# A change to a kernel

A Trainium2 kernel in Tile. Each change is traced through the code before it is run; then its result is given, and at the end why.

## The inputs

From the reference program:

~~~python
kernel_name = 'mk_adaln_ffn_d2_seqx_r4_bd91c2'
~~~

The reference program's inputs, by name, type and shape:

~~~text
x: float32 [128, 64, 1024]
cond_128: float32 [128, 128]
fside_S_0: float32 [64]
L0_cond_W0: float32 [128, 128]
L0_cond_b0: float32 [128]
L0_cond_W1: float32 [128, 128]
L0_cond_b1: float32 [128]
L0_cond_W2: float32 [128, 8]
L0_cond_b2: float32 [8]
L0_cond_weight: float32 [8, 64, 64, 1]
L0_cond_bias_k: float32 [8, 64]
L0_ffn_W_base: float32 [1024, 1024]
L0_ffn_b_base: float32 [1024]
L0_ffn_W_gate: float32 [8, 1024]
L0_ffn_W_thr: float32 [1, 1024]
L0_ffn_b_thr: float32 [1]
L0_ffn_A: float32 [8, 16, 1024]
L0_ffn_B: float32 [8, 1024, 16]
L1_cond_weight: float32 [64, 16, 9]
L1_cond_c_weight: float32 [64, 128]
L1_ffn_gate_w: float32 [8, 1024]
L1_ffn_base_w: float32 [1024, 1024]
L1_ffn_base_b: float32 [1024]
L1_ffn_lora_A: float32 [8, 16, 1024]
L1_ffn_lora_B: float32 [8, 1024, 16]
~~~

## The kernel

This version passes the check below.

~~~python
from contextlib import ExitStack
import concourse.bass as bass
import concourse.tile as tile
from concourse import mybir
from concourse.masks import make_identity
from concourse._compat import with_exitstack
F32 = mybir.dt.float32
FR = mybir.dt.float32r
U32 = mybir.dt.uint32
AF = mybir.ActivationFunctionType
ALU = mybir.AluOpType
AX = mybir.AxisListType
PSUM = bass.MemoryType.PSUM
DRAM = bass.MemoryType.DRAM
P = 128
H = 1024
KC = H // P
KH = KC // 2
NBLK = 64
NSUP = NBLK // 2
E = 8
ER = 128
NG = ER + 10
CUT = {
    "a": (290, ((NG, 0, 152), (0, 152, 442)), 0),
    "b": (292, ((0, 442, 732), (0, 732, H)), 580),
}
NR = 292
NCOL = 2 * 290 + 2 * 292
PIECE = 98
LPIECE = 97
@with_exitstack
def two_layers(
    ctx: ExitStack,
    tc: tile.TileContext,
    x: bass.AP,
    chain: bass.AP,
    rows: bass.AP,
    mixwb: bass.AP,
    w0a: bass.AP,
    w0b: bass.AP,
    bias0: bass.AP,
    lb0: bass.AP,
    toep: bass.AP,
    w1a: bass.AP,
    w1b: bass.AP,
    bias1: bass.AP,
    lb1: bass.AP,
    out: bass.AP,
):
    nc = tc.nc
    const = ctx.enter_context(tc.tile_pool(name="const", bufs=1))
    dram = ctx.enter_context(tc.tile_pool(name="dram", bufs=1, space=DRAM))
    wa_pool = ctx.enter_context(tc.tile_pool(name="wa", bufs=1))
    xin = ctx.enter_context(tc.tile_pool(name="xin", bufs=2))
    half = ctx.enter_context(tc.tile_pool(name="half", bufs=1))
    small = ctx.enter_context(tc.tile_pool(name="small", bufs=2))
    res = ctx.enter_context(tc.tile_pool(name="res", bufs=2))
    ps_m = ctx.enter_context(tc.tile_pool(name="ps_m", bufs=2, space=PSUM))
    ps_c = ctx.enter_context(tc.tile_pool(name="ps_c", bufs=6, space=PSUM))
    def psm(name):
        return ps_m.tile([P, 512], F32, name=name, tag="m")
    def psc(name):
        return ps_c.tile([P, 512], F32, name=name, tag="c")
    start = tc.tile_pool(name="start", bufs=1)
    startup = start.__enter__()
    warm = startup.tile([P, 512], mybir.dt.bfloat16, name="warm")
    nc.vector.memset(warm, 0.0)
    hot = startup.tile([P, 1], F32, name="hot")
    nc.scalar.activation(hot, warm[:, 0:1], AF.Gelu)
    chain_sb = startup.tile([P, 3 * P + E + 64 + 2], F32, name="chain_sb")
    nc.sync.dma_start(out=chain_sb, in_=chain)
    mixwb_sb = startup.tile([P, 64 * 65], F32, name="mixwb_sb")
    nc.gpsimd.memset(mixwb_sb[:, 0 : 32 * 65], 0.0)
    nc.vector.memset(mixwb_sb[:, 32 * 65 :], 0.0)
    for q in range(4):
        nc.sync.dma_start(out=mixwb_sb[0:E, q * 1040 : (q + 1) * 1040], in_=mixwb[:, q * 1040 : (q + 1) * 1040])
    attT = startup.tile([P, P], F32, name="attT")
    nc.vector.memset(attT, 0.0)
    rows_sb = startup.tile([P, E + 64], F32, name="rows_sb")
    nc.scalar.dma_start(out=rows_sb, in_=rows[0 : E + 64].partition_broadcast(P))
    bthr_sb = const.tile([P, 1], F32, name="bthr_sb")
    nc.scalar.dma_start(out=bthr_sb, in_=rows[E + 64 :].partition_broadcast(P))
    cond_sb, cW0_sb, cW1_sb, cW2_sb, cwT_sb, cb0_sb, cb1_sb = (
        chain_sb[:, c0:c1]
        for c0, c1 in (
            (0, P), (P, 2 * P), (2 * P, 3 * P), (3 * P, 3 * P + E), (3 * P + E, 3 * P + E + 64),
            (3 * P + E + 64, 3 * P + E + 65), (3 * P + E + 65, 3 * P + E + 66),
        )
    )
    cb2_sb, fs_sb = rows_sb[:, 0:E], rows_sb[:, E : E + 64]
    mixw_sb, mixb_sb = mixwb_sb[:, 0 : 64 * 64], mixwb_sb[:, 64 * 64 :]
    ident = const.tile([P, P], F32, name="ident")
    make_identity(nc, ident)
    iota = const.tile([P, E], F32, name="iota")
    nc.gpsimd.iota(iota, pattern=[[1, E]], base=0, channel_multiplier=0, allow_small_or_imprecise_dtypes=True)
    diag = const.tile([P, 8, P], F32, name="diag", tag="toep")
    nc.gpsimd.memset(diag[:, 0:4], 0.0)
    nbthr = const.tile([P, 1], F32, name="nbthr")
    nc.vector.tensor_scalar_mul(nbthr, bthr_sb, -1.0)
    def xtile(name, slot):
        return xin.tile([P, 8 * (P + 1)], F32, name=name, tag=f"x{slot}")
    def load_x(i):
        t = xtile(f"x_{i}", i // 2 % 2)
        nc.sync.dma_start(out=t[:, 0:H], in_=x[i])
        return t[:, 0:H]
    def split(t, raw, c):
        nc.scalar.copy(t[:, 0, c], raw)
        nc.vector.tensor_sub(t[:, 1, c], raw, t[:, 0, c].bitcast(F32))
    class Weights:
        SUMS = {5: (0, 1), 6: (3, 5), 7: (3, 0), 4: (2, 6)}
        def __init__(self, src, layer, g):
            self.src, self.layer, self.g = src, layer, g
            self.n = CUT[g][0]
            self.w = {}
            self.raw = {}
        def __getitem__(self, p):
            return self.w[p]
        def alloc(self, pool, ps=range(1, 8)):
            for p in ps:
                self.w[p] = pool.tile(
                    [P, 2, KH, self.n], FR, name=f"w{self.layer}{self.g}{p}", tag=f"w{self.g}{p}"
                )
        def load(self, ks, room, q0=0):
            nq = room.shape[2]
            for i, k in enumerate(ks):
                nc.sync.dma_start(out=room[:, i], in_=self.src[k][:, q0 : q0 + nq])
            for q in range(nq):
                self.raw[(1, 0, 3, 2)[q0 + q], ks] = room[:, :, q]
        def sum(self, p, ks, room=None, eng=nc.gpsimd):
            a, b = self.SUMS[p]
            if room is None:
                room = self.raw[a if p == 4 else b, ks]
            eng.tensor_sub(room, self.raw[a, ks], self.raw[b, ks])
            self.raw[p, ks] = room
        def move(self, p, ks, room):
            nc.scalar.copy(room, self.raw[p, ks])
            self.raw[p, ks] = room
        def split(self, p, ks):
            split(self.w[p], self.raw[p, ks], slice(ks[0], ks[-1] + 1))
    class Lora:
        def __init__(self, src, name):
            self.src, self.name = src, name
        def alloc(self):
            self.t = const.tile([P, 2, NCOL], FR, name=self.name, tag="lora")
        def load(self):
            self.alloc()
            for g in "ab":
                n, _, off = CUT[g]
                for d in range(2):
                    c = slice(off + d * n, off + d * n + n)
                    r = res.tile([P, NR], F32, name=f"{self.name}{off}_{d}", tag="c11", bufs=2)
                    nc.sync.dma_start(out=r[:, 0:n], in_=self.src[:, c])
                    split(self.t, r[:, 0:n], c)
    class Ahead:
        def __init__(self):
            self.room = diag[:, 4:8].rearrange("p k c -> p (k c)")
            self.w = {
                (g, p): dram.tile([P, 2, KH * CUT[g][0]], F32, name=f"wd{g}{p}") for g in "ab" for p in range(1, 8)
            }
            self.lora = dram.tile([P, 2, NCOL], F32, name="lorad")
            self.steps = self.all()
        def slot(self, i, m=PIECE, k=1):
            v = self.room[:, i * PIECE : (i + k) * PIECE]
            return v[:, 0:m] if k == 1 else v.rearrange("p (k c) -> p k c", k=k)[:, :, 0:m]
        def split(self, s, dst, c0, m):
            hi, lo = self.slot(3, m), self.slot(4, m)
            nc.vector.tensor_copy(hi.bitcast(FR), s)
            nc.vector.tensor_sub(lo.bitcast(FR), s, hi)
            nc.sync.dma_start(out=dst[:, :, c0 : c0 + m], in_=self.slot(3, m, 2))
        def all(self):
            for g, src in (("a", w1a), ("b", w1b)):
                width = KH * CUT[g][0]
                for u in range(src.shape[0]):
                    c0 = u * PIECE
                    m = min(PIECE, width - c0)
                    s0, s1, s2 = (self.slot(i, m) for i in range(3))
                    def split(p, s):
                        self.split(s, self.w[g, p], c0, m)
                    nc.sync.dma_start(out=self.slot(0, m, 3), in_=src[u][:, 0:3, 0:m])
                    yield
                    split(1, s0)
                    nc.gpsimd.tensor_sub(s0, s1, s0)
                    yield
                    split(5, s0)
                    nc.gpsimd.tensor_sub(s1, s2, s1)
                    nc.gpsimd.tensor_sub(s0, s2, s0)
                    yield
                    split(3, s2)
                    nc.sync.dma_start(out=s2, in_=src[u][:, 3, 0:m])
                    yield
                    split(7, s1)
                    yield
                    split(6, s0)
                    yield
                    split(2, s2)
                    nc.gpsimd.tensor_sub(s0, s2, s0)
                    yield
                    split(4, s0)
            for u in range(0, NCOL, 3 * LPIECE):
                nc.sync.dma_start(
                    out=self.slot(0, LPIECE, 3), in_=lb1[:, u : u + 3 * LPIECE].rearrange("p (k c) -> p k c", k=3)
                )
                for i in range(3):
                    yield
                    self.split(self.slot(i, LPIECE), self.lora, u + i * LPIECE, LPIECE)
        def step(self):
            next(self.steps, None)
        def fetch(self, W, pool, p):
            W.alloc(pool, (p,))
            nc.gpsimd.dma_start(out=W[p], in_=self.w[W.g, p].rearrange("p h (k c) -> p h k c", k=KH))
        def fetch_lora(self, B):
            B.alloc()
            nc.gpsimd.dma_start(out=B.t, in_=self.lora)
    def bias_row(src, name):
        t = const.tile([P, H], F32, name=name, tag="bias")
        nc.scalar.dma_start(out=t, in_=src.partition_broadcast(P))
        return t
    order = tc.manual_schedule()
    order.__enter__()
    def spin(name, n):
        t = psc(name)
        for _ in range(n):
            nc.tensor.matmul(t, lhsT=warm[:, 0:P], rhs=warm, start=True, stop=True)
    W0a = Weights(w0a, 0, "a")
    W0b = Weights(w0b, 0, "b")
    W1a = Weights(w1a, 1, "a")
    W1b = Weights(w1b, 1, "b")
    W0a.alloc(wa_pool)
    K01, K23 = (0, 1), (2, 3)
    for ks in (K01, K23):
        W0a.load(ks, startup.tile([P, 2, 4, W0a.n], F32, name=f"st0a{ks[0]}"))
    xs = {t: load_x(t) for t in (1, 0)}
    queue = [(p, ks) for p in (1, 2, 3, 6, 7, 5, 4) for ks in (K01, K23)]
    def fill(n):
        for _ in range(min(n, len(queue))):
            W0a.split(*queue.pop(0))
    spin("spin0", 8)
    hid = psm("hid0")
    nc.tensor.matmul(hid[:, 0:P], lhsT=cW0_sb, rhs=cond_sb, start=True, stop=True)
    h1 = startup.tile([P, P], F32, name="h1")
    nc.scalar.activation(h1, hid[:, 0:P], AF.Gelu, bias=cb0_sb)
    spin("spin1", 1)
    hid = psm("hid1")
    nc.tensor.matmul(hid[:, 0:P], lhsT=cW1_sb, rhs=h1, start=True, stop=True)
    h2 = startup.tile([P, P], F32, name="h2")
    nc.scalar.activation(h2, hid[:, 0:P], AF.Gelu, bias=cb1_sb)
    nc.scalar.activation(hot, h2[:, 0:1], AF.Exp)
    spin("spin2", 1)
    lg_ps = psm("lg_ps")
    nc.tensor.matmul(lg_ps[:, 0:E], lhsT=h2, rhs=cW2_sb, start=True, stop=True)
    spin("spin3", 6)
    lg = startup.tile([P, E], F32, name="lg")
    nc.vector.tensor_add(lg, lg_ps[:, 0:E], cb2_sb)
    nmx = startup.tile([P, 1], F32, name="nmx0")
    nc.vector.tensor_reduce(nmx, lg, AX.X, ALU.max, negate=True)
    fill(1)
    att = startup.tile([P, E], F32, name="att")
    asum = startup.tile([P, 1], F32, name="asum")
    nc.scalar.activation(att, lg, AF.Exp, bias=nmx, accum_out=asum)
    arec = startup.tile([P, 1], F32, name="arec")
    nc.vector.reciprocal(arec, asum)
    nc.vector.tensor_scalar_mul(att, att, arec)
    fill(1)
    at_ps = psm("at_ps")
    nc.tensor.transpose(at_ps[0:E, 0:P], att, ident)
    nc.vector.tensor_copy(attT[0:E], at_ps[0:E, 0:P])
    spin("spin4", 2)
    ab_ps = psm("ab_ps")
    nc.tensor.matmul(ab_ps[:, 0:64], lhsT=attT, rhs=mixb_sb, start=True, stop=True)
    ab = startup.tile([P, 64], F32, name="ab")
    nc.vector.tensor_copy(ab, ab_ps[:, 0:64])
    aggb = dram.tile([NBLK, P], F32, name="aggb")
    nc.scalar.dma_start(out=aggb.rearrange("n (b o) -> (n b) o", b=2), in_=ab)
    for ks in (K01, K23):
        W0a.sum(5, ks)
        W0a.sum(6, ks, startup.tile([P, 2, W0a.n], F32, name=f"ts0a{ks[0]}"))
    agg = startup.tile([P, 64, 64], F32, name="agg")
    av = agg.rearrange("b i o -> b (i o)")
    for q in range(8):
        mp = psc(f"mp_{q}")
        nc.tensor.matmul(mp, lhsT=attT, rhs=mixw_sb[:, q * 512 : (q + 1) * 512], start=True, stop=True)
        if q % 2:
            nc.vector.tensor_copy(av[:, q * 512 : (q + 1) * 512], mp)
        else:
            nc.scalar.copy(av[:, q * 512 : (q + 1) * 512], mp)
        if q % 2:
            fill(1)
    cx_ps = psm("cx_ps")
    nc.tensor.matmul(cx_ps[:, 0:64], lhsT=cond_sb, rhs=cwT_sb, start=True, stop=True)
    spin("spin5", 8)
    cx = startup.tile([P, 64], F32, name="cx")
    nc.vector.tensor_add(cx, cx_ps[:, 0:64], fs_sb)
    ctxb = dram.tile([NBLK, P], F32, name="ctxb")
    for t in (1, 0):
        for b in range(2):
            nc.sync.dma_start(
                out=diag[64 * b : 64 * b + 64, t, 64 * b : 64 * b + 64], in_=agg[2 * t + b : 2 * t + b + 1]
            )
    aggd = dram.tile([P, 64, 64], F32, name="aggd")
    nc.sync.dma_start(out=aggd, in_=agg)
    nc.scalar.dma_start(out=ctxb.rearrange("n (b o) -> (n b) o", b=2), in_=cx)
    for p in (7, 4):
        for ks in (K01, K23):
            W0a.sum(p, ks)
    fill(4)
    x1 = [dram.tile([P, KC, P], F32, name=f"x1_{i}", tag=f"x1_{i}") for i in range(NBLK)]
    SLOT = {"A21": "ta", "A22": "tb", "A12": "tb", "S1": "tc", "A11": "td"}
    class Tokens:
        def __init__(self, name):
            self.name = name
            self.op = {}
            self.t = {}
        def new(self, p):
            self.t[p] = half.tile([P, KH, P], F32, name=f"{p}_{self.name}", tag=SLOT[p])
        def load_ab(self, t, pool=None):
            i = 2 * self.j + t
            self.ab[t] = (pool or res).tile([P, P], F32, name=f"ab{t}_{self.name}", tag=f"ab{t if pool else 0}", bufs=1)
            nc.sync.dma_start(out=self.ab[t], in_=self.rows[i].partition_broadcast(P))
        def parts(self, p):
            h = half.tile([P, KH, P], FR, name=f"h{p}_{self.name}", tag="h" + p)
            nc.scalar.copy(h, self.t[p])
            l = half.tile([P, KH, P], FR, name=f"l{p}_{self.name}", tag="l" + p)
            nc.vector.tensor_sub(l, self.t[p], h.bitcast(F32))
            self.op[p] = (h, l)
        def s1(self, eng=nc.gpsimd):
            self.new("S1")
            eng.tensor_add(self.t["S1"], self.t["A21"], self.t["A22"])
        def s2(self):
            self.t["S2"] = t = self.t["A11"]
            nc.vector.tensor_sub(t, self.t["S1"], t)
        def s3(self):
            self.t["S3"] = t = self.t["A21"]
            nc.vector.tensor_sub(t, self.t["A11"], t)
        def s4(self):
            self.t["S4"] = t = self.t["A12"]
            nc.vector.tensor_sub(t, t, self.t["S2"])
        def all(self, fill):
            self.block(0, 0)
            self.parts("A11")
            self.block(1, 0)
            self.block(1, 1)
            self.s1(nc.vector)
            self.parts("A22")
            self.s3()
            self.s2()
            self.parts("S2")
            self.block(0, 1)
            fill(1)
            self.parts("A12")
            fill(1)
            self.s4()
            self.parts("S3")
            fill(1)
            self.parts("S1")
            fill(1)
            self.parts("S4")
            fill(10)
            self.plus(1)
            self.plus(0)
    LEFT = {1: "A11", 2: "A12", 3: "S4", 4: "A22", 5: "S1", 6: "S2", 7: "S3"}
    def prod(p, ps, tok, w, n, first):
        h, l = tok.op[LEFT[p]]
        wt = w[p]
        for k in range(KH):
            for m, (lhs, rhs) in enumerate(((h, 0), (h, 1), (l, 0))):
                nc.tensor.matmul(
                    ps[:, 0:n], lhsT=lhs[:, k], rhs=wt[:, rhs, k],
                    start=first and k == 0 and m == 0, stop=k == KH - 1 and m == 2,
                    skip_group_check=not first,
                )
    class Nothing:
        def __getattr__(self, name):
            return lambda *_: None
    class Pair:
        def __init__(self, src, layer, Wa, Wb, B, gating):
            self.name = src.name
            self.src = src
            self.W, self.B = {"a": Wa, "b": Wb}, B
            self.gating = gating
            self.bank = {}
            self.r = {}
            self.hw = {}
        def prod(self, g, p):
            b = {1: "X", 2: "X", 6: "Y", 7: "Y", 5: "Z", 3: "Z", 4: "V"}[p]
            first = p in (1, 6, 5, 4)
            if first:
                self.bank[g + b] = psc(f"{g}{b}_{self.name}")
            prod(p, self.bank[g + b], self.src, self.W[g], CUT[g][0], first)
        def rtile(self, g, what, bufs=1):
            t = res.tile([P, NR], F32, name=f"{what}_{g}{self.name}", tag=what, bufs=bufs)
            self.r[g + what] = t
            return t[:, 0 : CUT[g][0]]
        def keep(self, g):
            nc.scalar.copy(self.rtile(g, "p1", 2), self.bank[g + "X"][:, 0 : CUT[g][0]])
        def part(self, g, what):
            n = CUT[g][0]
            nc.vector.tensor_add(self.rtile(g, what), self.bank[g + "Y"][:, 0:n], self.r[g + "p1"][:, 0:n])
        def rest(self, g):
            self.add_resid(nc.gpsimd, self.r[g + "r1"], g, 0, 1)
        def both(self, g):
            n = CUT[g][0]
            p1 = self.r[g + "p1"]
            nc.vector.tensor_add(p1[:, 0:n], self.bank[g + "Z"][:, 0:n], p1[:, 0:n])
            self.add_resid(nc.gpsimd, self.r[g + "r2"], g, 1, 0)
            self.add_resid(nc.gpsimd, p1, g, 1, 1)
        def gate(self, t):
            nm = f"{self.name}_{t}"
            hw = small.tile([P, NG], F32, name=f"hw_{nm}", tag="hw", bufs=1)
            if t == 0:
                src = self.bank["aX"]
            else:
                src = hw
                nc.vector.tensor_add(src, self.bank["aV"][:, 0:NG], self.r["ar2"][:, 0:NG])
            w = self.gating(nm, src[:, ER:NG])
            nc.vector.tensor_mul(
                hw[:, 0:ER].rearrange("p (e r) -> p e r", e=E),
                src[:, 0:ER].rearrange("p (e r) -> p e r", e=E),
                w.unsqueeze(2).to_broadcast([P, E, 16]),
            )
            self.hw[t] = hw
        def turn(self, t):
            nm = f"{self.name}_{t}"
            tp = psm(f"tp_{nm}")
            nc.tensor.transpose(tp[:, 0:P], self.hw[t][:, 0:ER], ident)
            hh = small.tile([P, P], FR, name=f"hh_{nm}", tag="hh")
            hl = small.tile([P, P], FR, name=f"hl_{nm}", tag="hl")
            nc.scalar.copy(hh, tp[:, 0:P])
            nc.vector.tensor_sub(hl, tp[:, 0:P], hh.bitcast(F32))
            self.hw[t] = (hh, hl)
        def moe(self, g, b):
            t, d = {"X": (0, 0), "Z": (0, 1), "V": (1, 0), "Y": (1, 1)}[b]
            n, _, off = CUT[g]
            hh, hl = self.hw[t]
            c = slice(off + d * n, off + (d + 1) * n)
            bh, bl = self.B.t[:, 0, c], self.B.t[:, 1, c]
            for m, (lhs, rhs) in enumerate(((hh, bh), (hh, bl), (hl, bh))):
                nc.tensor.matmul(
                    self.bank[g + b][:, 0:n], lhsT=lhs, rhs=rhs, start=False, stop=m == 2,
                    skip_group_check=True,
                )
        def add_resid(self, eng, dst, g, t, d, other=None):
            o, c0, c1 = CUT[g][1][d]
            for v, a0, a1 in self.src.resid(t, c0, c1):
                dd = dst[:, o + a0 - c0 : o + a1 - c0]
                src = dd if other is None else other[:, o + a0 - c0 : o + a1 - c0]
                if len(v.shape) == 3:
                    dd = dd.rearrange("p (u v) -> p u v", u=v.shape[1])
                    src = src.rearrange("p (u v) -> p u v", u=v.shape[1])
                eng.tensor_add(dd, src, v)
        def done(self, g, b):
            t, d = {"X": (0, 0), "Z": (0, 1), "V": (1, 0), "Y": (1, 1)}[b]
            o, c0, c1 = CUT[g][1][d]
            m = o + c1 - c0
            if b == "X":
                self.rtile(g, "c11", 2)
                dst = self.r[g + "c11"]
                self.add_resid(nc.vector, dst, g, 0, 0, self.bank[g + "X"])
            else:
                dst = src = self.r[g + {"Z": "r1", "V": "r2", "Y": "p1"}[b]]
                if g + b == "bZ":
                    self.rtile(g, "c11", 2)
                    dst = self.r[g + "c11"]
                nc.vector.tensor_add(dst[:, o:m], self.bank[g + b][:, o:m], src[:, o:m])
            self.src.store(t, c0, c1, dst[:, o:m])
    def pieces(v, row, c0, c1):
        _, nrow, width = v.shape
        boxes = []
        c = c0
        while c < c1:
            u, a = row(c // width), c % width
            if a or c1 - c < width:
                m = min(width - a, c1 - c)
                boxes.append((v[:, u, a : a + m], c, c + m))
            else:
                k = 1
                while c + (k + 1) * width <= c1 and row(c // width + k) == u + k:
                    k += 1
                m = k * width
                boxes.append((v[:, u : u + k], c, c + m))
            c += m
        return boxes
    def gate0(nm, g):
        mx = small.tile([P, 1], F32, name=f"nm_{nm}", tag="nm")
        nc.vector.tensor_reduce(mx, g[:, 0:E], AX.X, ALU.max, negate=True)
        ex = small.tile([P, E], F32, name=f"ex_{nm}", tag="ex")
        es = small.tile([P, 1], F32, name=f"es_{nm}", tag="es")
        nc.scalar.activation(ex, g[:, 0:E], AF.Exp, bias=mx, accum_out=es)
        th = small.tile([P, 1], F32, name=f"th_{nm}", tag="th")
        nc.scalar.activation(th, g[:, E : E + 1], AF.Exp, bias=nbthr, scale=-1.0)
        nc.vector.tensor_scalar(th, th, 1.0, 8.0, ALU.add, ALU.mult)
        nc.vector.reciprocal(th, th)
        er = small.tile([P, 1], F32, name=f"er_{nm}", tag="er")
        nc.vector.reciprocal(er, es)
        ad = small.tile([P, E], F32, name=f"ad_{nm}", tag="ad")
        nc.vector.tensor_scalar(ad, ex, er, th, ALU.mult, ALU.subtract)
        nc.vector.tensor_scalar_max(ad, ad, 0.0)
        ws = small.tile([P, 1], F32, name=f"ws_{nm}", tag="ws")
        nc.vector.tensor_reduce(ws, ad, AX.X, ALU.add)
        wz = small.tile([P, 1], F32, name=f"wz_{nm}", tag="wz")
        nc.vector.scalar_tensor_tensor(wz, ws, 0.0, ws, ALU.is_equal, ALU.add)
        nc.vector.reciprocal(wz, wz)
        w = small.tile([P, E], F32, name=f"w_{nm}", tag="wt")
        nc.vector.tensor_scalar(w, ad, wz, 2.0, ALU.mult, ALU.mult)
        return w
    class Source0(Tokens):
        def __init__(self, j):
            super().__init__(f"a{j}")
            self.rows = aggb
            self.j = j
            self.x = {}
            self.ab = {}
        def loads(self, after=None):
            for t in (1, 0):
                i = 2 * self.j + t
                self.x[t] = load_x(i)
            self.mixing()
        def mixing(self):
            for t in (1, 0):
                i = 2 * self.j + t
                if self.j == 0:
                    self.load_ab(t, startup)
                    continue
                dg = diag[:, 2 * (self.j % 2) + t, :]
                for b in range(2):
                    nc.sync.dma_start(out=dg[64 * b : 64 * b + 64, 64 * b : 64 * b + 64], in_=aggd[2 * i + b])
        def block(self, t, n):
            p = (("A11", "A12"), ("A21", "A22"))[t][n]
            self.new(p)
            m = psm(f"mx_{self.name}_{t}_{n}")
            xt = self.x[t]
            dg = diag[:, 2 * (self.j % 2) + t, :]
            for q in range(KH):
                k = KH * n + q
                nc.tensor.matmul(
                    m[:, q * P : (q + 1) * P], lhsT=xt[:, k * P : (k + 1) * P], rhs=dg, start=True, stop=True
                )
            nc.vector.tensor_add(
                self.t[p],
                m.rearrange("p (k c) -> p k c", k=KH),
                self.ab[t].unsqueeze(1).to_broadcast([P, KH, P]),
            )
        def plus(self, t):
            nc.gpsimd.tensor_add(self.x[t], self.x[t], bias0_sb)
        def resid(self, t, c0, c1):
            return pieces(self.x[t].rearrange("p (t s) -> p s t", s=8), lambda u: (u + 4) % 8, c0, c1)
        def store(self, t, c0, c1, src):
            o = x1[2 * self.j + t].rearrange("p s t -> p (s t)")
            nc.sync.dma_start(out=o[:, c0:c1], in_=src)
        def residual(self):
            pass
        def residual_plus(self):
            pass
    def gate1(nm, g):
        mx = small.tile([P, E], F32, name=f"mx_{nm}", tag="ex")
        nc.vector.max(mx, g[:, 0:E])
        ix = small.tile([P, E], U32, name=f"ix_{nm}", tag="ix")
        nc.vector.max_index(ix, mx, g[:, 0:E])
        df = small.tile([P, 1], F32, name=f"df_{nm}", tag="nm")
        nc.vector.tensor_sub(df, mx[:, 1:2], mx[:, 0:1])
        w2 = small.tile([P, 1], F32, name=f"w2_{nm}", tag="es")
        nc.scalar.activation(w2, df, AF.Exp)
        w1_ = small.tile([P, 1], F32, name=f"w1_{nm}", tag="th")
        nc.vector.tensor_scalar(w1_, w2, 1.0, 0.5, ALU.add, ALU.mult)
        nc.vector.reciprocal(w1_, w1_)
        nc.vector.tensor_mul(w2, w2, w1_)
        o1 = small.tile([P, E], F32, name=f"o1_{nm}", tag="ad")
        nc.vector.scalar_tensor_tensor(
            o1, iota, ix[:, 0:1], w1_.to_broadcast([P, E]), ALU.is_equal, ALU.mult
        )
        o2 = small.tile([P, E], F32, name=f"o2_{nm}", tag="ad2")
        nc.vector.scalar_tensor_tensor(
            o2, iota, ix[:, 1:2], w2.to_broadcast([P, E]), ALU.is_equal, ALU.mult
        )
        w = small.tile([P, E], F32, name=f"w_{nm}", tag="wt")
        nc.vector.tensor_add(w, o1, o2)
        return w
    class Source1(Tokens):
        def __init__(self, j):
            super().__init__(f"b{j}")
            self.rows = ctxb
            self.j = j
            self.x = {}
            self.ab = {}
            self.r = {}
        def loads(self):
            for t in (1, 0):
                i = 2 * self.j + t
                xf = xtile(f"xc_{i}", 0)
                xc = xf.rearrange("p (s t) -> p s t", s=8)
                nc.gpsimd.memset(xc[0:64, :, 0:1], 0.0)
                nc.gpsimd.memset(xc[64:128, :, P : P + 1], 0.0)
                v = x1[i].rearrange("(g c) s t -> s c g t", c=16)
                for s in range(8):
                    o = 1 if s < 4 else 0
                    nc.sync.dma_start(out=xc[16 * s : 16 * s + 16, :, o : o + P], in_=v[s])
                self.x[t] = xc
        def plus(self, t):
            pass
        def residual(self):
            for t in (0, 1):
                i = 2 * self.j + t
                r = xtile(f"xr_{i}", 1)
                rv = r[:, 0:H].rearrange("p (s t) -> p s t", s=8)
                nc.sync.dma_start(out=rv[:, 4:8], in_=x1[i][:, 0:4])
                nc.sync.dma_start(out=rv[:, 0:4], in_=x1[i][:, 4:8])
                self.r[t] = r[:, 0:H]
        def residual_plus(self):
            for t in (0, 1):
                nc.gpsimd.tensor_add(self.r[t], self.r[t], bias1_sb)
        def block(self, t, n):
            lo_, hi_ = (("A11", "A12"), ("A21", "A22"))[t]
            if n == 0:
                self.new(lo_)
                self.new(hi_)
            m = psm(f"cv_{self.name}_{t}_{n}")
            xc = self.x[t]
            for g in range(4):
                for j in range(2):
                    nc.tensor.matmul(
                        m[:, g * P : (g + 1) * P],
                        lhsT=xc[:, 4 * n + g, j : j + P],
                        rhs=toep_sb[:, g, j, :],
                        start=j == 0,
                        stop=j == 1,
                    )
            mv = m.rearrange("p (g q o) -> p g q o", g=4, q=8)
            bv = self.ab[t][:, 64 * n : 64 * n + 64].rearrange("p (g o) -> p g o", g=4).unsqueeze(2)
            for q0, p in ((0, lo_), (KH, hi_)):
                nc.vector.tensor_add(
                    self.t[p][:, :, 64 * n : 64 * n + 64].rearrange("p q (g o) -> p g q o", g=4),
                    mv[:, :, q0 : q0 + KH],
                    bv.to_broadcast([P, 4, KH, 16]),
                )
        def resid(self, t, c0, c1):
            return pieces(self.r[t].rearrange("p (s t) -> p t s", s=8), lambda u: u, c0, c1)
        def store(self, t, c0, c1, src):
            nc.sync.dma_start(out=out[2 * self.j + t][:, c0:c1], in_=src)
    def run_pair(pr, nxt, steps=None, late=False):
        steps = steps or {}
        def at(place):
            for f in steps.get(place, ()):
                f()
        def loads():
            nxt.loads()
            nxt.load_ab(1)
        pr.src.residual()
        at("a0")
        if not late:
            loads()
        pr.prod("a", 1)
        pr.keep("a")
        at("a1")
        pr.prod("a", 6)
        pr.part("a", "r1")
        at("a6")
        pr.prod("a", 2)
        pr.gate(0)
        pr.src.residual_plus()
        at("a2")
        pr.prod("a", 7)
        pr.part("a", "r2")
        pr.rest("a")
        at("a7")
        pr.prod("a", 5)
        pr.both("a")
        at("a5")
        pr.prod("a", 4)
        pr.turn(0)
        pr.gate(1)
        at("a4")
        pr.prod("a", 3)
        at("a3")
        if late:
            loads()
        for b in "XZ":
            pr.moe("a", b)
            pr.done("a", b)
        pr.prod("b", 4)
        nxt.block(1, 0)
        nxt.block(1, 1)
        nxt.load_ab(0)
        pr.turn(1)
        at("b4")
        pr.prod("b", 1)
        pr.keep("b")
        nxt.s1()
        nxt.parts("A22")
        for b in "VY":
            pr.moe("a", b)
            pr.done("a", b)
        at("b1")
        pr.prod("b", 6)
        pr.part("b", "r1")
        pr.rest("b")
        nxt.block(0, 0)
        nxt.block(0, 1)
        nxt.plus(1)
        at("b6")
        pr.prod("b", 2)
        nxt.parts("A11")
        nxt.s3()
        nxt.s2()
        at("b2")
        pr.prod("b", 7)
        pr.part("b", "r2")
        nxt.parts("S2")
        at("b7")
        pr.prod("b", 5)
        pr.both("b")
        nxt.plus(0)
        nxt.parts("A12")
        for b in "XV":
            pr.moe("b", b)
            pr.done("b", b)
        nxt.s4()
        at("b5")
        pr.prod("b", 3)
        nxt.parts("S3")
        for b in "YZ":
            pr.moe("b", b)
            pr.done("b", b)
        nxt.parts("S1")
        nxt.parts("S4")
        at("b3")
    src = Source0(0)
    src.x = xs
    src.mixing()
    bias0_sb = bias_row(bias0, "bias0_sb")
    src.all(fill)
    B0 = Lora(lb0, "lora0")
    B0.load()
    start.__exit__(None, None, None)
    wb_pool = ctx.enter_context(tc.tile_pool(name="wb", bufs=1))
    K0, K1, K2, K3 = ((k,) for k in range(KH))
    class Second:
        def __init__(self, W, slot):
            self.W, self.slot = W, slot
        def spare(self, t):
            r = half.tile([P, KH * P], F32, name=f"st{self.W.layer}{t}{len(self.W.raw)}", tag=t)
            return r[:, 0 : self.W.n].unsqueeze(1)
        def load0(self):
            W = self.W
            for ks in (K0, K1):
                t = xtile(f"st{W.layer}{ks[0]}", self.slot)
                W.load(ks, t[:, 0 : 3 * W.n].rearrange("p (k q c) -> p k q c", k=1, q=3))
        def load1(self):
            W = self.W
            self.own = wb_pool.tile([P, 2, 4, W.n], F32, name=f"st{W.layer}w", tag="wb5")
            W.load(K23, self.own[:, :, 0:2])
            W.load(K23, self.own[:, :, 2:3], 3)
            for ks, t, q in ((K0, "tc", 3), (K1, "td", 3), (K2, "ta", 2), (K3, "tb", 2)):
                W.load(ks, self.spare(t).unsqueeze(1), q)
        def sums0(self):
            W = self.W
            for i, ks in enumerate((K0, K1)):
                W.sum(5, ks, self.own[:, i, 3:4])
                t = res.tile([P, NR], F32, name=f"ws{W.layer}{i}", tag="c11", bufs=2)
                W.sum(6, ks, t[:, 0 : W.n].unsqueeze(1))
                W.sum(7, ks)
        def raws0(self):
            W = self.W
            for p in (2, 1, 3):
                for ks in (K0, K1):
                    W.split(p, ks)
            for ks in (K0, K1):
                W.sum(4, ks, eng=nc.vector)
        def rest0(self):
            W = self.W
            for p in (6, 7, 4):
                for ks in (K0, K1):
                    W.split(p, ks)
            for ks, t in ((K0, "tc"), (K1, "td")):
                W.move(5, ks, self.spare(t))
        def raws1(self):
            W = self.W
            W.split(1, K23)
            W.sum(5, K23)
            W.split(2, K23)
            for i, ks in enumerate((K2, K3)):
                W.split(3, ks)
                for p in (0, 1, 2, 5):
                    W.raw[p, ks] = W.raw[p, K23][:, i : i + 1]
                t = res.tile([P, NR], F32, name=f"ws{W.layer}{i + 2}", tag="c11", bufs=2)
                W.sum(6, ks, t[:, 0 : W.n].unsqueeze(1))
                W.sum(4, ks)
                W.sum(7, ks)
        def rest1(self):
            W = self.W
            for ks, t in ((K2, "ta"), (K3, "tb")):
                W.move(5, ks, self.spare(t))
            for p in (6, 4, 7):
                for ks in (K2, K3):
                    W.split(p, ks)
            W.alloc(wb_pool, (5,))
            for ks in (K0, K1, K2, K3):
                W.split(5, ks)
    two0 = Second(W0b, 1)
    two0.load0()
    steps0 = {
        "a0": [lambda: W0b.alloc(wb_pool, (1, 2, 3, 4, 6, 7)), two0.load1, two0.sums0],
        "a1": [two0.raws0],
        "a6": [two0.rest0],
        "a2": [two0.raws1],
        "a7": [two0.rest1],
    }
    B1 = Lora(lb1, "lora1")
    ahead = Ahead()
    def fetch(W, pool, *ps):
        return [lambda p=p: ahead.fetch(W, pool, p) for p in ps]
    steps_mid = {k: [ahead.step] for k in ("a6", "a2", "a5", "b4", "b6", "b7", "b3")}
    steps_last = {
        "a6": fetch(W1a, wa_pool, 1),
        "a2": fetch(W1a, wa_pool, 6),
        "a7": fetch(W1a, wa_pool, 2),
        "a5": fetch(W1a, wa_pool, 7),
        "a4": fetch(W1a, wa_pool, 5),
        "a3": fetch(W1a, wa_pool, 4),
        "b4": fetch(W1a, wa_pool, 3),
        "b6": fetch(W1b, wb_pool, 4),
        "b2": fetch(W1b, wb_pool, 1),
        "b7": fetch(W1b, wb_pool, 6),
        "b5": fetch(W1b, wb_pool, 2),
        "b3": fetch(W1b, wb_pool, 7),
    }
    for j in range(NSUP):
        last_ = j == NSUP - 1
        if last_:
            toep_sb = const.tile([P, 4, 2, P], F32, name="toep_sb", tag="toep")
            nc.sync.dma_start(out=toep_sb, in_=toep)
        nxt = Source1(0) if last_ else Source0(j + 1)
        run_pair(
            Pair(src, 0, W0a, W0b, B0, gate0), nxt, steps_last if last_ else steps_mid if j else steps0, j == 0
        )
        src = nxt
    bias1_sb = bias_row(bias1, "bias1_sb")
    steps1 = {
        "a1": fetch(W1b, wb_pool, 5, 3),
        "a6": [lambda: ahead.fetch_lora(B1)],
    }
    for j in range(NSUP):
        nxt = Source1(j + 1) if j + 1 < NSUP else Nothing()
        run_pair(Pair(src, 1, W1a, W1b, B1, gate1), nxt, None if j else steps1)
        src = nxt
    order.__exit__(None, None, None)
def _layout(a):
    import numpy as np
    f = {k: np.asarray(v) for k, v in a.items()}
    perm = np.arange(H).reshape(P, 8)[:, [4, 5, 6, 7, 0, 1, 2, 3]].T.reshape(-1)
    major = np.arange(H).reshape(P, 8).T.reshape(-1)
    def weights(base, low, gates, order, rows):
        bt = base.T[:, order]
        head = np.zeros((H, NG), np.float32)
        head[:, 0:ER] = low.reshape(ER, H).T
        n = ER
        for g in gates:
            head[:, n : n + g.shape[0]] = g.T
            n += g.shape[0]
        res = []
        for g in "ab":
            n, halves, _ = CUT[g]
            q = np.zeros((2, 2, P, KH, n), np.float32)
            for d, (o, c0, c1) in enumerate(halves):
                w = np.zeros((H, n), np.float32)
                if o:
                    w[:, 0:o] = head
                w[:, o : o + c1 - c0] = bt[:, c0:c1]
                q[:, d] = rows(w)
            res.append(q.reshape(4, P, KH, n)[[0, 1, 3, 2]].transpose(2, 1, 0, 3))
        return res
    def cut(q):
        t = q.transpose(1, 2, 0, 3).reshape(P, 4, -1)
        t = np.pad(t, ((0, 0), (0, 0), (0, -t.shape[2] % PIECE)))
        return t.reshape(P, 4, -1, PIECE).transpose(2, 0, 1, 3)
    def lora(b, order):
        bt = b.transpose(0, 2, 1).reshape(ER, H)[:, order]
        res = np.zeros((ER, NCOL), np.float32)
        for n, halves, off in CUT.values():
            for d, (o, c0, c1) in enumerate(halves):
                res[:, off + d * n + o : off + d * n + o + c1 - c0] = bt[:, c0:c1]
        return res
    w0 = weights(
        f["L0_ffn_W_base"], f["L0_ffn_A"], [f["L0_ffn_W_gate"], f["L0_ffn_W_thr"]], perm,
        lambda w: w.reshape(2, KH, P, -1).transpose(0, 2, 1, 3),
    )
    ident = np.arange(H)
    w1 = weights(
        f["L1_ffn_base_w"], f["L1_ffn_lora_A"], [f["L1_ffn_gate_w"]], ident,
        lambda w: w.reshape(P, 2, KH, -1).transpose(1, 0, 2, 3),
    )
    mw = f["L0_cond_weight"][..., 0]
    cw = f["L1_cond_weight"].reshape(4, 16, 16, 9)
    toep = np.zeros((8, 16, 4, 2, 8, 16), np.float32)
    for s in range(8):
        for j in range(2):
            for p in range(8):
                k = 8 * j + s - p
                if 0 <= k <= 8:
                    toep[s, :, :, j, p, :] = cw[:, :, :, k].transpose(2, 0, 1)
    d = {
        "x": f["x"].reshape(NBLK, P, H),
        "chain": np.concatenate(
            [
                f["cond_128"].T, f["L0_cond_W0"], f["L0_cond_W1"], f["L0_cond_W2"], f["L1_cond_c_weight"].T,
                f["L0_cond_b0"].reshape(P, 1), f["L0_cond_b1"].reshape(P, 1),
            ],
            axis=1,
        ),
        "rows": np.concatenate([f["L0_cond_b2"], f["fside_S_0"], f["L0_ffn_b_thr"]]),
        "mixwb": np.concatenate([mw.transpose(0, 2, 1).reshape(E, 64 * 64), f["L0_cond_bias_k"]], axis=1),
        "w0a": w0[0],
        "w0b": w0[1],
        "bias0": f["L0_ffn_b_base"],
        "lb0": lora(f["L0_ffn_B"], perm),
        "toep": toep.reshape(P, 4, 2, P),
        "w1a": cut(w1[0]),
        "w1b": cut(w1[1]),
        "bias1": f["L1_ffn_base_b"][major],
        "lb1": lora(f["L1_ffn_lora_B"], ident),
    }
    return {k: np.ascontiguousarray(v) for k, v in d.items()}
def kernel(**inputs):
    import concourse.bacc as bacc
    from concourse.bass_utils import run_bass_kernel_spmd as run
    nc = bacc.Bacc("TRN2", target_bir_lowering=False, num_devices=1)
    arrays, args = {}, []
    for name, a in _layout(inputs).items():
        arrays[f"in_{name}"] = a
        args.append(nc.dram_tensor(f"in_{name}", a.shape, mybir.dt.from_np(a.dtype), kind="ExternalInput").ap())
    args.append(nc.dram_tensor("out_0", (NBLK, P, H), F32, kind="ExternalOutput").ap())
    with tile.TileContext(nc) as tc:
        two_layers(tc, *args)
    r = run(nc, [arrays], core_ids=[0])
    return r.results[0]["out_0"].reshape(P, 64, H)
~~~

## The check

Each version is built for the chip and then run in the instruction-level simulator with its race detector on. The run must end, and the outputs must be finite and agree with the reference within bounds. A version can fail by a data race, a semaphore race, a deadlock, NaN or inf, wrong values, a read of memory that it has not written, or a refusal by the build. The simulator fills memory that was never written with NaN and refuses most reads of bytes that still belong to an earlier tile. Tile gives a tile its slot at its first write; tiles of one tag take their slots in the order in which the code first writes them, while other ready work may be reordered; a deadlock over slots is found when the kernel is built. The race detector takes semaphore waits and drains, with what follows from them, as order. Queue order serves between TensorE's matmuls and transposes, except in the row-tile case below; on another engine it does not order a compute instruction's write after an earlier compute instruction's read, whatever the distance. It also counts as data races, when nothing orders them, two engines on one PSUM bank and 32-partition quadrant, reads included; two matmuls from different row tiles of one tiling mode into one bank and quadrant; and two Pool instructions in which different Q7 cores both read or both write the same 16 partitions, the cores being counted from each operand's start partition. A wait on an engine's compute instruction covers its earlier compute instructions. Most reads of SBUF or PSUM bytes last written under another tensor's name are refused, padding included.

## Change 1, to the kernel above

~~~diff
--- before.py
+++ after.py
@@ -27,8 +27,7 @@
 }
 NR = 292
 NCOL = 2 * 290 + 2 * 292
-PIECE = 98
-LPIECE = 97
+PIECE = 73
 @with_exitstack
 def two_layers(
     ctx: ExitStack,
@@ -159,53 +158,77 @@
                 (g, p): dram.tile([P, 2, KH * CUT[g][0]], F32, name=f"wd{g}{p}") for g in "ab" for p in range(1, 8)
             }
             self.lora = dram.tile([P, 2, NCOL], F32, name="lorad")
+            self.queue = []
+            self.pair = 3
             self.steps = self.all()
-        def slot(self, i, m=PIECE, k=1):
+        def slot(self, i, k=1):
             v = self.room[:, i * PIECE : (i + k) * PIECE]
-            return v[:, 0:m] if k == 1 else v.rearrange("p (k c) -> p k c", k=k)[:, :, 0:m]
+            return v if k == 1 else v.rearrange("p (k c) -> p k c", k=k)
+        def later(self, out, in_):
+            self.queue.append((out, in_))
         def split(self, s, dst, c0, m):
-            hi, lo = self.slot(3, m), self.slot(4, m)
+            i = self.pair
+            self.pair = 8 - i
+            hi, lo = self.slot(i)[:, 0:m], self.slot(i + 1)[:, 0:m]
             nc.vector.tensor_copy(hi.bitcast(FR), s)
             nc.vector.tensor_sub(lo.bitcast(FR), s, hi)
-            nc.sync.dma_start(out=dst[:, :, c0 : c0 + m], in_=self.slot(3, m, 2))
+            self.later(dst[:, :, c0 : c0 + m], self.slot(i, 2)[:, :, 0:m])
         def all(self):
-            for g, src in (("a", w1a), ("b", w1b)):
-                width = KH * CUT[g][0]
-                for u in range(src.shape[0]):
-                    c0 = u * PIECE
-                    m = min(PIECE, width - c0)
-                    s0, s1, s2 = (self.slot(i, m) for i in range(3))
-                    def split(p, s):
-                        self.split(s, self.w[g, p], c0, m)
-                    nc.sync.dma_start(out=self.slot(0, m, 3), in_=src[u][:, 0:3, 0:m])
-                    yield
-                    split(1, s0)
-                    nc.gpsimd.tensor_sub(s0, s1, s0)
-                    yield
-                    split(5, s0)
-                    nc.gpsimd.tensor_sub(s1, s2, s1)
-                    nc.gpsimd.tensor_sub(s0, s2, s0)
-                    yield
-                    split(3, s2)
-                    nc.sync.dma_start(out=s2, in_=src[u][:, 3, 0:m])
-                    yield
-                    split(7, s1)
-                    yield
-                    split(6, s0)
-                    yield
-                    split(2, s2)
-                    nc.gpsimd.tensor_sub(s0, s2, s0)
-                    yield
-                    split(4, s0)
-            for u in range(0, NCOL, 3 * LPIECE):
-                nc.sync.dma_start(
-                    out=self.slot(0, LPIECE, 3), in_=lb1[:, u : u + 3 * LPIECE].rearrange("p (k c) -> p k c", k=3)
-                )
-                for i in range(3):
-                    yield
-                    self.split(self.slot(i, LPIECE), self.lora, u + i * LPIECE, LPIECE)
+            s0, s1, s2 = 0, 1, 2
+            units = [(g, src[u], u * PIECE) for g, src in (("a", w1a), ("b", w1b)) for u in range(src.shape[0])]
+            def load(i, u, q):
+                if u < len(units):
+                    self.later(self.slot(i), units[u][1][:, q])
+            load(s0, 0, 0)
+            load(s1, 0, 1)
+            load(s2, 0, 2)
+            yield
+            for u, (g, _, c0) in enumerate(units):
+                m = min(PIECE, KH * CUT[g][0] - c0)
+                a, b, c = (self.slot(i)[:, 0:m] for i in (s0, s1, s2))
+                def split(p, s):
+                    self.split(s, self.w[g, p], c0, m)
+                split(1, a)
+                nc.gpsimd.tensor_sub(a, b, a)
+                yield
+                split(5, a)
+                nc.gpsimd.tensor_sub(b, c, b)
+                nc.gpsimd.tensor_sub(a, c, a)
+                yield
+                split(3, c)
+                load(s2, u, 3)
+                yield
+                split(7, b)
+                load(s1, u + 1, 0)
+                yield
+                split(6, a)
+                yield
+                split(2, c)
+                nc.gpsimd.tensor_sub(a, c, a)
+                load(s2, u + 1, 1)
+                yield
+                split(4, a)
+                load(s0, u + 1, 2)
+                yield
+                s0, s1, s2 = s1, s2, s0
+            cuts = list(range(0, NCOL, PIECE))
+            def load_lora(j):
+                if j < len(cuts):
+                    m = min(PIECE, NCOL - cuts[j])
+                    self.later(self.slot(j % 3)[:, 0:m], lb1[:, cuts[j] : cuts[j] + m])
+            for j in range(3):
+                load_lora(j)
+            yield
+            for j, c0 in enumerate(cuts):
+                m = min(PIECE, NCOL - c0)
+                self.split(self.slot(j % 3)[:, 0:m], self.lora, c0, m)
+                load_lora(j + 3)
+                yield
         def step(self):
-            next(self.steps, None)
+            for out_, in_ in self.queue:
+                nc.scalar.dma_start(out=out_, in_=in_)
+            self.queue = []
+            self.left = next(self.steps, None)
         def fetch(self, W, pool, p):
             W.alloc(pool, (p,))
             nc.gpsimd.dma_start(out=W[p], in_=self.w[W.g, p].rearrange("p h (k c) -> p h k c", k=KH))
@@ -808,20 +831,18 @@
     ahead = Ahead()
     def fetch(W, pool, *ps):
         return [lambda p=p: ahead.fetch(W, pool, p) for p in ps]
-    steps_mid = {k: [ahead.step] for k in ("a6", "a2", "a5", "b4", "b6", "b7", "b3")}
+    steps_mid = {k: [ahead.step] for k in ("a6", "a2", "a5", "a3", "b4", "b6", "b7", "b3")}
     steps_last = {
         "a6": fetch(W1a, wa_pool, 1),
-        "a2": fetch(W1a, wa_pool, 6),
-        "a7": fetch(W1a, wa_pool, 2),
-        "a5": fetch(W1a, wa_pool, 7),
-        "a4": fetch(W1a, wa_pool, 5),
-        "a3": fetch(W1a, wa_pool, 4),
-        "b4": fetch(W1a, wa_pool, 3),
-        "b6": fetch(W1b, wb_pool, 4),
-        "b2": fetch(W1b, wb_pool, 1),
-        "b7": fetch(W1b, wb_pool, 6),
-        "b5": fetch(W1b, wb_pool, 2),
-        "b3": fetch(W1b, wb_pool, 7),
+        "a7": fetch(W1a, wa_pool, 6),
+        "a5": fetch(W1a, wa_pool, 2),
+        "a3": fetch(W1a, wa_pool, 7),
+        "b4": fetch(W1a, wa_pool, 5),
+        "b1": fetch(W1a, wa_pool, 4),
+        "b6": fetch(W1a, wa_pool, 3),
+        "b2": fetch(W1b, wb_pool, 4),
+        "b5": fetch(W1b, wb_pool, 1),
+        "b3": fetch(W1b, wb_pool, 6),
     }
     for j in range(NSUP):
         last_ = j == NSUP - 1
@@ -835,8 +856,11 @@
         src = nxt
     bias1_sb = bias_row(bias1, "bias1_sb")
     steps1 = {
-        "a1": fetch(W1b, wb_pool, 5, 3),
-        "a6": [lambda: ahead.fetch_lora(B1)],
+        "a0": [lambda: ahead.fetch_lora(B1)],
+        "a1": fetch(W1b, wb_pool, 2),
+        "a2": fetch(W1b, wb_pool, 7),
+        "a5": fetch(W1b, wb_pool, 5),
+        "a3": fetch(W1b, wb_pool, 3),
     }
     for j in range(NSUP):
         nxt = Source1(j + 1) if j + 1 < NSUP else Nothing()
~~~

### Trace

1. The diff, hunk by hunk.
- `PIECE` goes from 98 to 73 and `LPIECE` disappears. This changes `cut` in `_layout` and the staging room.
- `Ahead.__init__` gains `queue` and `pair`, and `slot` loses its `m`.
- `later` collects DMAs, and `split` alternates between slot pairs 3/4 and 5/6.
- `all` is rewritten: rotating slots s0..s2, queued loads, and a LoRA tail in 73-column cuts.
- `step` issues the queued DMAs on `nc.scalar`, then advances the generator.
- `steps_mid` gains "a3", giving eight places.
- `steps_last` and `steps1` place the weight fetches differently. `fetch_lora` moves to "a0".

2. Space and shapes. The room is `diag[:, 4:8]`, 4·128 = 512 columns. Seven slots of 73 take 511, so slot 6 ends at column 511. `self.pair = 8 - i` goes 3, 5, 3, so the pairs are 3/4 and 5/6. `cut` pads to a multiple of 73: group a has 4·290 = 1160, padded to 1168, 16 units; group b has 4·292 = 1168, 16 units. `units` holds 32. The last a unit has c0 = 1095 and m = 65; its load fills 73 columns, the last 8 from host zeros, and only 65 are read. Shapes agree.

3. Does a queued load overwrite a slot still in use? `step` issues the whole queue before `next`, so a load queued in call n is issued at the head of call n+1.
- First unit: call 1 queues q0, q1, q2 into slots 0, 1, 2. Call 2 issues them and runs `split(1, a)` and `a = b - a`. Call 3 does 5, then b = c-b and a = c-a. Call 4 does `split(3, c)` and queues q3 into c; call 5 issues it and splits b as 7, then queues the next q0 into b.
- Call 6 splits a as 6. Call 7 splits c (q3) as 2, makes a = c-a, and queues the next q1 into c. Call 8 splits a as 4 and queues the next q2 into a.
- The rotation `s0, s1, s2 = s1, s2, s0` makes the new slots hold q0, q1, q2.
Each load follows the last reader of its slot in code order, and Tile makes the waits from those accesses. Nothing is clobbered.

4. Is a hi/lo pair overwritten before its store is recorded? A split queues its store; the next call issues it and then writes the other pair. The pair returns two splits later, after the store was issued, and Tile orders write after read. Only one split occurs per call. The operands are the vector copy and subtract already used, and ScalarE may issue plain DMAs. This closes.

5. Are the fetches placed after the last use of the old weights? In the last layer-0 pair group a runs 1, 6, 2, 7, 5, 4, 3. Fetch 1 is at "a6", 6 at "a7", 2 at "a5" (after prod 7), 7 at "a3", then 5 at "b4", 4 at "b1", 3 at "b6". All follow the last read. For group b the order is 4, 1, 6, 2, 7, 5, 3: fetch 4 at "b2", 1 at "b5", 6 at "b3". In layer 1, fetch 2, 7, 5, 3 occur at "a1", "a2", "a5", "a3", all before the b products that need them. `fetch_lora` at "a0" takes the "lora" slot after B0's last `moe` in the earlier pair, and precedes the first `moe` of layer 1. No cycle of slots appears.

6. Are all bytes of the DRAM tiles written before they are fetched? This needs the number of calls. Yields in `all`:
- one after the first three loads: 1;
- seven per unit (after 1, 5, 3, 7, 6, 2, 4): 32·7 = 224, running total 225;
- one after the LoRA loads: 226;
- LoRA cuts: `range(0, 1164, 73)`, where NCOL = 580 + 584 = 1164, gives 16 cuts, the last at 1095 with m = 69: 242.
The store queued by call 242 would need call 243 to be issued.

7. Calls available. `steps_mid` has the keys a6, a2, a5, a3, b4, b6, b7, b3: eight. The choice is `steps_last if last_ else steps_mid if j else steps0`, with NSUP = 32. So j = 0 uses `steps0`, j = 31 uses `steps_last`, and j = 1..30 use `steps_mid`: 30·8 = 240 calls. Neither `steps0`, `steps_last` nor `steps1` calls `step`, and `fetch` and `fetch_lora` do not flush `queue`.
The older code resolves consistently: 24 units with 7 yields give 168, twelve LoRA yields make 180, so call 181 ends it, inside 7·30 = 210.

8. Where the 240 calls stop. Call 225 ends unit 31 with product 4; its store is issued in call 226. All `wd` tiles are therefore complete. Call 226 queues the LoRA loads, and call 227 + j splits cut j. Call 239 splits cut 12, and call 240 issues that store, then splits cut 13 (c0 = 949) and queues its store. No call 241 follows. Cuts 13, 14 and 15 never reach `lorad`: columns 949 to 1163, in both the hi and lo planes, stay unwritten.

9. Does anything read those columns? `fetch_lora` runs `nc.gpsimd.dma_start(out=B.t, in_=self.lora)` over the whole [P, 2, 1164] tile at "a0" of the first layer-1 pair. No other line writes `self.lora`. In use, `moe("b", ...)` with d = 1 takes columns 872 to 1163, which includes 949 onwards, so the matmuls for "bZ" and "bY" would take NaN too. The first event is the fetch itself, reading DRAM never written.

10. Other places. The dropped queue entries leave no semaphore waiting, since the DMAs are never created. `toep_sb` takes the tag of `diag` at j = 31; the last staging access is at "b3" of j = 30, earlier in code order, so this replacement is ordered by the slot release.

11. Weighing. The rotation, pair alternation and fetch order hold. The shortfall of three calls is plain arithmetic and holds on every schedule: 215 columns of the layer-1 LoRA matrix are fetched unwritten. The forecast is a read of never-written memory at `fetch_lora`, with NaN in the outputs as the same fault if the copy itself were let through.

Verdict before the run: it reads memory that it has not written, or goes out of bounds (chance of passing: 3 in 100).

### Result

The version produced NaN or inf.

~~~text
NonfiniteError: lorad_442 has 55040 nan elements, 18.470790378006875%
~~~

## Trying a fix

Step 8 of the trace found this fault. Columns 949 to 1163 of `lorad` are 215, and 128·2·215 = 55040, the nan count in the message; over 128·2·1164 = 297984 elements that is 18.47%. A ninth place in `steps_mid` supplies the calls before `toep_sb` takes the staging slot.

~~~diff
--- before.py
+++ after.py
@@ -832,5 +832,5 @@
     def fetch(W, pool, *ps):
         return [lambda p=p: ahead.fetch(W, pool, p) for p in ps]
-    steps_mid = {k: [ahead.step] for k in ("a6", "a2", "a5", "a3", "b4", "b6", "b7", "b3")}
+    steps_mid = {k: [ahead.step] for k in ("a6", "a2", "a5", "a3", "b4", "b6", "b2", "b7", "b3")}
     steps_last = {
         "a6": fetch(W1a, wa_pool, 1),
~~~

Nine places in thirty pairs give 270 calls, and the last LoRA store needs call 243, so `lorad` is complete before `fetch_lora`. Calls past the end find an empty queue and a finished generator. No tile or slot is added. What remains is a fault behind the first one, in the layer-1 fetches or products that the failed run may not have reached; their order against the old weights reads as sound. Chance of passing: 91 in 100.

The patched version passed the check.

The pass confirms that `lorad` is now complete before `fetch_lora`, and that the layer-1 fetches and products behind it hold in the simulator; the patched version was not run on a chip. The patch cures the fault and keeps the whole change except its eight-place pacing. The calls now end well inside the 270. "a7" or "a4", also empty in `steps_mid`, would give the same count. The slot rotation and pair alternation were not tested alone.

## Why change 1 failed

The rule comes from the code and the check: every byte of `lorad` must be stored before `fetch_lora` copies the whole tile, and a queued store exists only once a further `step` issues it. Before the change, 180 yields fitted into 210 calls, and `split` issued its store at once.

A chip would be harmed too (not run): whatever that DRAM held would be loaded into `B.t` and multiplied by `moe`.

The trace in hindsight. Steps 6 to 8 decided it, by counting 242 yields against 240 calls and adding the queue's delay of one call. Step 9 placed the first event at the fetch, and the message names that tile. The failing result says nothing by itself of the slot rotation in step 3 or the tag release in step 10; the patched version keeps both and passes.

To carry over. When a change puts a delayed queue in front of a generator that is advanced from fixed places, count the yields plus the final flush against the number of calls, and compare this with the bytes that the later whole-tile fetch reads.
